# A change to a kernel

A Trainium2 kernel in Tile for eight cores. Each change is traced through the code before it is run; then its result is given, and at the end why.

## The reference

~~~python
import numpy as np
import jax
import jax.numpy as jnp
def _softmax(x, axis=-1):
    return jax.nn.softmax(x, axis=axis)
def _gelu(x):
    return jax.nn.gelu(x, approximate=True)
def _silu(x):
    return jax.nn.silu(x)
def _sigmoid(x):
    return jax.nn.sigmoid(x)
def _layernorm(x, axis=-1, eps=1e-05):
    m = jnp.mean(x, axis=axis, keepdims=True)
    v = jnp.var(x, axis=axis, keepdims=True)
    return (x - m) / jnp.sqrt(v + eps)
def _scatter_add(tgt, idx, src, axis=0):
    return tgt.at[idx].add(src)
def _segment_sum(src, seg, n):
    return jax.ops.segment_sum(src, seg, n)
kernel_name = 'mk_macaron_d1_jaxref_r4_230e6f'
def setup_float32(seed: int=0):
    np.random.seed(seed)
    _w = jnp.asarray
    def _L0_attn_setup():
        import jax, jax.numpy as jnp
        import numpy as np
        B, S, D, H = (2, 256, 256, 16)
        DK = D // H
        DE = D // 8
        SCALE = 1.0 / float(np.sqrt(DK))
        def _reference_tuple_inner(X, Wq, Wk, Wv, Wo, We):
            b, s, d = X.shape
            h, dk = (H, d // H)
            ctx = X @ We.T
            influence = jnp.einsum('bqe,bke->bqk', ctx, ctx)
            def heads(W):
                return (X @ W.T).reshape(b, s, h, dk).transpose(0, 2, 1, 3)
            Q, K, V = (heads(Wq), heads(Wk), heads(Wv))
            scores = jnp.einsum('bhqd,bhkd->bhqk', Q, K) * SCALE + 0.1 * influence[:, None]
            attn = jax.nn.softmax(scores, axis=-1)
            out = jnp.einsum('bhqk,bhkd->bhqd', attn, V)
            out = out.transpose(0, 2, 1, 3).reshape(b, s, d) @ Wo.T
            return (out, attn)
        key = jax.random.key(0)
        ks = jax.random.split(key, 6)
        p = lambda k, shape: jax.random.normal(k, shape, dtype=jnp.float32) * 0.02
        return {'X': jax.random.normal(ks[0], (B, S, D), dtype=jnp.float32), 'Wq': p(ks[1], (D, D)), 'Wk': p(ks[2], (D, D)), 'Wv': p(ks[3], (D, D)), 'Wo': p(ks[4], (D, D)), 'We': p(ks[5], (DE, D))}
    _L0_attn_in = _L0_attn_setup()
    def _L0_ffn_setup():
        import jax, jax.numpy as jnp
        import numpy as np
        BLOCK = 16
        _GRID = jnp.array([0.0, 0.5, 1.0, 1.5, 2.0, 3.0, 4.0, 6.0], dtype=jnp.float32)
        _MID = jnp.array([0.25, 0.75, 1.25, 1.75, 2.5, 3.5, 5.0], dtype=jnp.float32)
        def fp4_quant_dequant(x):
            shape = x.shape
            xb = x.reshape(shape[:-1] + (shape[-1] // BLOCK, BLOCK))
            scale = jnp.max(jnp.abs(xb), axis=-1, keepdims=True) / 6.0
            scale = jnp.maximum(scale, jnp.float32(1e-12))
            xn = xb / scale
            idx = jnp.searchsorted(_MID, jnp.abs(xn))
            q = _GRID[idx] * jnp.sign(xn) * scale
            return q.reshape(shape)
        def fp4_linear(x, w):
            xq = fp4_quant_dequant(x)
            wq = fp4_quant_dequant(w)
            return jnp.einsum('bsk,nk->bsn', xq, wq)
        key = jax.random.key(0)
        k1, k2, k3, k4 = jax.random.split(key, 4)
        H, I = (256, 704)
        x = jax.random.normal(k1, (4, 1024, H), dtype=jnp.float32)
        w_gate = jax.random.normal(k2, (I, H), dtype=jnp.float32) * 0.02
        w_up = jax.random.normal(k3, (I, H), dtype=jnp.float32) * 0.02
        w_down = jax.random.normal(k4, (H, I), dtype=jnp.float32) * 0.02
        return {'x': x, 'w_gate': w_gate, 'w_up': w_up, 'w_down': w_down}
    _L0_ffn_in = _L0_ffn_setup()
    _d = {'L0_attn_X': _L0_attn_in['X'], 'L0_attn_Wq': _L0_attn_in['Wq'], 'L0_attn_Wk': _L0_attn_in['Wk'], 'L0_attn_Wv': _L0_attn_in['Wv'], 'L0_attn_Wo': _L0_attn_in['Wo'], 'L0_attn_We': _L0_attn_in['We'], 'L0_ffn_w_gate': _L0_ffn_in['w_gate'], 'L0_ffn_w_up': _L0_ffn_in['w_up'], 'L0_ffn_w_down': _L0_ffn_in['w_down']}
    _x0 = _d['L0_attn_X']
    _d['L0_attn_X'] = jax.random.normal(jax.random.fold_in(jax.random.key(0), 1), (1, 4096, 256), dtype=_x0.dtype)
    del _x0
    return _d
def reference_float32(L0_attn_X, L0_attn_Wq, L0_attn_Wk, L0_attn_Wv, L0_attn_Wo, L0_attn_We, L0_ffn_w_gate, L0_ffn_w_up, L0_ffn_w_down):
    def _L0_attn_ref(X, Wq, Wk, Wv, Wo, We):
        import jax, jax.numpy as jnp
        import numpy as np
        B, S, D, H = (2, 256, 256, 16)
        DK = D // H
        DE = D // 8
        SCALE = 1.0 / float(np.sqrt(DK))
        def _reference_tuple_inner(X, Wq, Wk, Wv, Wo, We):
            b, s, d = X.shape
            h, dk = (H, d // H)
            ctx = X @ We.T
            influence = jnp.einsum('bqe,bke->bqk', ctx, ctx)
            def heads(W):
                return (X @ W.T).reshape(b, s, h, dk).transpose(0, 2, 1, 3)
            Q, K, V = (heads(Wq), heads(Wk), heads(Wv))
            scores = jnp.einsum('bhqd,bhkd->bhqk', Q, K) * SCALE + 0.1 * influence[:, None]
            attn = jax.nn.softmax(scores, axis=-1)
            out = jnp.einsum('bhqk,bhkd->bhqd', attn, V)
            out = out.transpose(0, 2, 1, 3).reshape(b, s, d) @ Wo.T
            return (out, attn)
        return _reference_tuple_inner(X, Wq, Wk, Wv, Wo, We)[0]
    def _L0_ffn_ref(x, w_gate, w_up, w_down):
        import jax, jax.numpy as jnp
        import numpy as np
        BLOCK = 16
        _GRID = jnp.array([0.0, 0.5, 1.0, 1.5, 2.0, 3.0, 4.0, 6.0], dtype=jnp.float32)
        _MID = jnp.array([0.25, 0.75, 1.25, 1.75, 2.5, 3.5, 5.0], dtype=jnp.float32)
        def fp4_quant_dequant(x):
            shape = x.shape
            xb = x.reshape(shape[:-1] + (shape[-1] // BLOCK, BLOCK))
            scale = jnp.max(jnp.abs(xb), axis=-1, keepdims=True) / 6.0
            scale = jnp.maximum(scale, jnp.float32(1e-12))
            xn = xb / scale
            idx = jnp.searchsorted(_MID, jnp.abs(xn))
            q = _GRID[idx] * jnp.sign(xn) * scale
            return q.reshape(shape)
        def fp4_linear(x, w):
            xq = fp4_quant_dequant(x)
            wq = fp4_quant_dequant(w)
            return jnp.einsum('bsk,nk->bsn', xq, wq)
        gate = fp4_linear(x, w_gate)
        y = fp4_linear(x, w_up)
        h = jax.nn.silu(gate) * y
        return fp4_linear(h, w_down)
    x = L0_attn_X
    x = x + 0.5 * _L0_ffn_ref(_layernorm(x, axis=-1), L0_ffn_w_gate, L0_ffn_w_up, L0_ffn_w_down)
    x = x + _L0_attn_ref(_layernorm(x, axis=-1), L0_attn_Wq, L0_attn_Wk, L0_attn_Wv, L0_attn_Wo, L0_attn_We)
    x = x + 0.5 * _L0_ffn_ref(_layernorm(x, axis=-1), L0_ffn_w_gate, L0_ffn_w_up, L0_ffn_w_down)
    return x
_drawn_inputs = setup_float32
def setup_float32(seed=0):
    import zlib
    import numpy as np
    out = dict(_drawn_inputs(seed))
    spreads = {}
    factors = {'L0_attn_Wq': 8.0,
     'L0_attn_Wk': 8.0,
     'L0_attn_Wv': 8.0,
     'L0_attn_Wo': 8.0,
     'L0_attn_We': 8.0}
    for name, (base, spread) in spreads.items():
        noise = np.random.default_rng([zlib.crc32(name.encode()), seed]).standard_normal(out[name].shape)
        drawn = base * np.exp(spread * noise) if base else spread * noise
        out[name] = jnp.asarray(drawn.astype(out[name].dtype))
    for name, factor in factors.items():
        out[name] = (out[name] * factor).astype(out[name].dtype)
    return out
def setup_inputs():
    return {k: jnp.asarray(v).astype(jnp.bfloat16) for k, v in setup_float32(0).items()}
def reference(**inputs):
    out = reference_float32(**{k: v.astype(jnp.float32) for k, v in inputs.items()})
    return jax.tree.map(lambda v: v.astype(jnp.bfloat16), out)
~~~

## The kernel

This version passes the check below.

~~~python
import math
import concourse.bass as bass
from concourse import mybir
F32 = mybir.dt.float32
BF = mybir.dt.bfloat16
I32 = mybir.dt.int32
I16 = mybir.dt.int16
OP = mybir.AluOpType
AF = mybir.ActivationFunctionType
AX = mybir.AxisListType
ALL = ("core_a", "core_b", "hbm")
GROUPS = [list(range(8))]
D = 256
INNER = 704
BLK = 16
NT = 4
SHARD = INNER // 8
HALF = INNER // 2
DEPTH = 64
SHIFT_ROW = 48
OCT = 128.0 / math.log(2.0)
SHIFT = 64.0
DVE_EVERY = 6
def input_shard_spec():
    return {
        "L0_attn_X": (None, ALL, None),
        "L0_attn_Wq": (ALL, None),
        "L0_attn_Wk": (ALL, None),
        "L0_attn_Wv": (ALL, None),
        "L0_ffn_w_gate": (ALL, None),
        "L0_ffn_w_up": (ALL, None),
        "L0_ffn_w_down": (ALL, None),
    }
def kernel(tc, ins, outs):
    nc = tc.nc
    x_in = ins["L0_attn_X"]
    out = outs[0]
    from contextlib import ExitStack
    with ExitStack() as ctx:
        const = ctx.enter_context(tc.tile_pool(name="const", bufs=1))
        big = ctx.enter_context(tc.tile_pool(name="big", bufs=1))
        work = ctx.enter_context(tc.tile_pool(name="work", bufs=4))
        small = ctx.enter_context(tc.tile_pool(name="small", bufs=8))
        ppool = ctx.enter_context(tc.tile_pool(name="ppool", bufs=16))
        ps_sc = ctx.enter_context(tc.tile_pool(name="ps_sc", bufs=3, space=bass.MemoryType.PSUM))
        ps_pv = ctx.enter_context(tc.tile_pool(name="ps_pv", bufs=1, space=bass.MemoryType.PSUM))
        ps_mi = ctx.enter_context(tc.tile_pool(name="ps_mi", bufs=1, space=bass.MemoryType.PSUM))
        def bc(ap, n):
            return ap.unsqueeze(2).to_broadcast([ap.shape[0], ap.shape[1], n])
        xraw = const.tile([128, NT, D], BF, name="xraw")
        xv = x_in[0, :, :].rearrange("(t p) d -> p t d", p=128)
        wraw = const.tile([128, 688], BF, name="wraw")
        nc.sync.dma_start(out=wraw[0:SHARD, 0:256], in_=ins["L0_ffn_w_gate"][:, :])
        nc.scalar.dma_start(out=wraw[0:SHARD, 256:512], in_=ins["L0_ffn_w_up"][:, :])
        nc.gpsimd.dma_start(out=xraw[:, 0, :], in_=xv[:, 0, :])
        nc.sync.dma_start(out=xraw[:, 1:NT, :], in_=xv[:, 1:NT, :])
        nc.scalar.dma_start(out=wraw[:, 512:688],
                            in_=ins["L0_ffn_w_down"][:, :].rearrange("n (q i) -> (n q) i", q=4))
        identf = const.tile([128, 128], F32, name="identf")
        nc.gpsimd.memset(identf[:], 1.0)
        nc.gpsimd.affine_select(out=identf[:], in_=identf[:], pattern=[[-1, 128]], base=0,
                                channel_multiplier=1, compare_op=OP.is_equal, fill=0.0)
        ident = const.tile([128, 128], BF, name="ident")
        nc.gpsimd.tensor_copy(ident[:], identf[:])
        nat = {}
        for nm in ("q", "k"):
            nat[nm] = const.tile([128, D], BF, name="nat" + nm)
            nc.gpsimd.memset(nat[nm][:], 0.0)
        for nm in ("q", "k"):
            w = ins["L0_attn_W" + nm]
            for h in range(2):
                nc.sync.dma_start(out=nat[nm][64 * h:64 * h + 16, :], in_=w[16 * h:16 * h + 16, :])
                nc.sync.dma_start(out=nat[nm][64 * h + 16:64 * h + 48, :], in_=ins["L0_attn_We"][:, :])
        natv = const.tile([32, D], BF, name="natv")
        nc.sync.dma_start(out=natv[:], in_=ins["L0_attn_Wv"][:, :])
        nato = const.tile([128, 2, D], BF, name="nato")
        nc.sync.dma_start(out=nato[:], in_=ins["L0_attn_Wo"][:, :].rearrange("(a p) d -> p a d", p=128))
        rowm = const.tile([1, 3, 128], F32, name="rowm")
        nc.gpsimd.memset(rowm[:], 0.0)
        for h in range(2):
            b = 64 * h
            nc.gpsimd.memset(rowm[:, 0, b:b + 16], 0.25 * OCT)
            nc.gpsimd.memset(rowm[:, 0, b + 16:b + 48], 0.1 * OCT)
            nc.gpsimd.memset(rowm[:, 1, b + SHIFT_ROW:b + SHIFT_ROW + 1], -SHIFT * OCT)
            nc.gpsimd.memset(rowm[:, 2, b + SHIFT_ROW:b + SHIFT_ROW + 2], 1.0)
        mhalf = const.tile([128, NT], F32, name="mhalf")
        nc.gpsimd.memset(mhalf[:], -0.5)
        ones = const.tile([128, 1], F32, name="ones")
        nc.gpsimd.memset(ones[:], 1.0)
        one1 = const.tile([1, 1], F32, name="one1")
        nc.gpsimd.memset(one1[:], 1.0)
        clk = {"pe": 0.0, "act": 0.0, "dve": 0.0, "pool": 0.0}
        LAT = {"pe": 0.2, "act": 0.2, "dve": 0.14, "pool": 0.2}
        cur = [None]
        chains = []
        class Chain:
            def __init__(self, g, pri, t=0.0, tol=0.02):
                self.g, self.pri, self.t, self.tol = g, pri, t, tol
                self.ended = False
                self.req = None
                self.resume()
            def resume(self):
                prev, cur[0] = cur[0], self
                try:
                    self.req = next(self.g)
                except StopIteration:
                    self.ended = True
                cur[0] = prev
            def start(self):
                if self.req[0] == "ev":
                    return math.inf
                at = max(self.t, clk[self.req[0]])
                for ring in self.req[2:]:
                    at = max(at, ring.free())
                return at
        in_order = [False]
        def spawn(g, pri, tol=0.02, at=None):
            if in_order[0]:
                for _ in g:
                    pass
                return
            t = at if at is not None else (cur[0].t if cur[0] else 0.0)
            chains.append(Chain(g, pri, t, tol))
        def now():
            return cur[0].t
        def delay(x):
            cur[0].t += x
        class Ring:
            def __init__(self, n):
                self.n, self.out = n, []
            def free(self):
                k = len(self.out) - self.n
                return -1.0 if k < 0 else math.inf if self.out[k] is None else self.out[k]
            def take(self):
                self.out.append(None)
                return len(self.out) - 1
            def give(self, k):
                self.out[k] = now()
            def live(self):
                return sum(x is None for x in self.out[-self.n:])
        sc_ring, pd_ring, p_ring, h_ring = Ring(3), Ring(6), Ring(12), Ring(5)
        class Lock:
            held, t = False, 0.0
        mi = Lock()
        def grab():
            yield ("ev", lambda: None if mi.held else mi.t)
            mi.held = True
        def drop():
            mi.held = False
            mi.t = now()
        marks = {}
        def mark(what):
            marks[what] = now()
        def need(what):
            yield ("ev", lambda: marks.get(what))
        def drive():
            while chains:
                chains.sort(key=lambda c: c.pri)
                for c in list(chains):
                    while not c.ended and c.req[0] == "ev":
                        t = c.req[1]()
                        if t is None:
                            break
                        c.t = max(c.t, t)
                        c.resume()
                chains[:] = [c for c in chains if not c.ended]
                if not chains:
                    return
                st = [(c.start(), c) for c in chains]
                at = min(x for x, _ in st)
                if at == math.inf:
                    raise RuntimeError("every chain waits: " + str([(c.pri, c.req) for c in chains]))
                first = next(c for x, c in st if x <= at + 1e-9)
                for x, c in st:
                    if c.req[0] == first.req[0] and x <= at + (c.tol if c.pri < first.pri - 0.05 else 0.02):
                        at, first = x, c
                        break
                e, cost = first.req[0], first.req[1]
                clk[e] = at + cost
                first.t = at + cost + LAT[e]
                first.resume()
                if first.ended:
                    chains.remove(first)
        attending, heavy = [False], [0]
        def moments(xs, tagp):
            T = len(xs)
            st = small.tile([128, T, 6], F32, name="ln_st" + tagp)
            mv = small.tile([128, T, 2], F32, name="ln_mv" + tagp)
            r = small.tile([128, T], F32, name="ln_r" + tagp)
            for i, xa in enumerate(xs):
                yield ("dve", 0.34)
                nc.vector.bn_stats(out=st[:, i, :], in_=xa)
            yield ("dve", 0.07 * T)
            for i in range(T):
                nc.vector.bn_aggr(out=mv[:, i, :], in_=st[:, i, :])
            yield ("pool", 0.9)
            nc.gpsimd.tensor_scalar(out=r[:], in0=mv[:, :, 1], scalar1=1e-5, scalar2=None, op0=OP.add)
            nc.gpsimd.tensor_tensor(out=r[:], in0=r[:], in1=mhalf[:, 0:T], op=OP.pow)
            return mv, r
        def normalize(xa, oa, mv, r, i):
            yield ("dve", 0.33)
            nc.vector.tensor_scalar(out=oa, in0=xa, scalar1=mv[:, i, 0:1], scalar2=r[:, i:i + 1],
                                    op0=OP.subtract, op1=OP.mult)
        def layernorm(xa, oa, tagp):
            mv, r = yield from moments([xa], tagp)
            yield from normalize(xa, oa, mv, r, 0)
        def quant(src, dst, N, floor, tagp, R=128):
            nb = N // BLK
            us = N / 960.0 + 0.065
            s3 = src.rearrange("p (b k) -> p b k", k=BLK)
            am = small.tile([R, nb], F32, name="q_am" + tagp)
            inv = small.tile([R, nb], F32, name="q_inv" + tagp)
            yield ("dve", us)
            nc.vector.tensor_reduce(out=am[:], in_=s3, axis=AX.X, op=OP.max, apply_absolute_value=True)
            yield ("dve", 0.08)
            nc.vector.tensor_scalar(out=am[:], in0=am[:], scalar1=1.0 / 6.0, scalar2=floor, op0=OP.mult, op1=OP.max)
            yield ("dve", nb * 8 / 960.0)
            nc.vector.reciprocal(inv[:], am[:])
            v = work.tile([R, N], F32, name="q_v" + tagp, bufs={"h": 5, "x": 4}.get(tagp, 1))
            c = work.tile([R, N], BF, name="q_c" + tagp, bufs={"h": 5, "x": 4}.get(tagp, 1))
            v3 = v[:].rearrange("p (b k) -> p b k", k=BLK)
            yield ("dve", us)
            nc.vector.scalar_tensor_tensor(out=v3, in0=s3, scalar=1.0 - 2.0 ** -22, in1=bc(inv[:], BLK),
                                           op0=OP.mult, op1=OP.mult)
            yield ("dve", us / 2 + 0.03)
            nc.vector.tensor_scalar(out=c[:].bitcast(I16), in0=v[:].bitcast(I16).rearrange("p (n w) -> p n w", w=2)[:, :, 1],
                                    scalar1=0x7F80, scalar2=None, op0=OP.bitwise_and)
            yield ("dve", us / 4 + 0.04)
            nc.vector.tensor_scalar(out=c[:], in0=c[:], scalar1=1.0, scalar2=1.5 * 2.0 ** 22, op0=OP.max, op1=OP.mult)
            yield ("dve", us)
            nc.vector.tensor_add(v[:], v[:], c[:])
            yield ("dve", us)
            nc.vector.tensor_sub(v[:], v[:], c[:])
            yield ("dve", us)
            nc.vector.tensor_mul(dst.rearrange("p (b k) -> p b k", k=BLK), v3, bc(am[:], BLK))
        GATHER = 4.2
        def gather(dst, src, pat, kind="repeat"):
            yield ("pool", GATHER)
            with tc.collective(replica_groups=GROUPS, shared_outs=[dst], sems=1) as cc:
                (recv,) = cc.sems
                inc = cc.remote_dma_broadcast_einops(dst, src, remote_sem=recv, **{kind: pat})
                cc.wait_inc(recv, inc, acquire=[dst])
        def evac(dst, src, cost):
            if attending[0]:
                yield ("dve", cost)
                nc.vector.tensor_copy(dst, src)
            else:
                yield ("act", cost)
                nc.scalar.copy(dst, src)
        wall = const.tile([128, 8, 608], BF, name="wall")
        wq = const.tile([128, 688], BF, name="wq")
        wsend = const.tile([128, 608], BF, name="wsend")
        nc.gpsimd.memset(wsend[:, 352:608], 0.0)
        def weights_in():
            yield from quant(wraw[0:SHARD, 0:512], wq[0:SHARD, 0:512], 512, 1e-12, "wi", SHARD)
            yield from grab()
            yield ("pe", 0.5)
            pw = ps_mi.tile([128, 352], BF, name="pw", tag="mi")
            for a in range(4):
                nc.tensor.transpose(pw[:, a * SHARD:(a + 1) * SHARD], wq[0:SHARD, a * 128:(a + 1) * 128],
                                    ident[0:SHARD, 0:SHARD])
            yield from evac(wsend[:, 0:352], pw[:, 0:352], 0.36)
            drop()
            yield from gather(wall[:, :, 0:352], wsend[:, 0:352], "R p f -> S p R f")
            mark("in")
        def weights_down():
            yield from quant(wraw[:, 512:688], wq[:, 512:688], 176, 1e-12, "wd")
            yield from grab()
            yield ("pe", 0.4)
            pw = ps_mi.tile([128, 256], BF, name="pw", tag="mi")
            for a in range(2):
                nc.tensor.transpose(pw[0:SHARD, a * 128:(a + 1) * 128],
                                    wq[:, 512 + a * SHARD:512 + (a + 1) * SHARD], ident[:])
            yield ("act", 0.35)
            for a in range(2):
                nc.scalar.copy(
                    wsend[0:SHARD, 352 + a * 128:352 + (a + 1) * 128].rearrange("p (q n) -> p n q", q=4),
                    pw[0:SHARD, a * 128:(a + 1) * 128].rearrange("p (n q) -> p n q", q=4))
            drop()
            yield from gather(wall[:, :, 352:608], wsend[:, 352:608], "R p f -> S p R f")
            mark("down")
        wT = {}
        wvT = const.tile([128, 2, 32], BF, name="wvT")
        woT = const.tile([128, 2, 256], BF, name="woT")
        qscale = const.tile([128, 1], F32, name="qscale")
        qbias = const.tile([128, 1], F32, name="qbias")
        kbias = const.tile([128, 1], F32, name="kbias")
        def attn_weights():
            yield from grab()
            yield ("pe", 1.2)
            psr = ps_mi.tile([128, 3], F32, name="psr", tag="mi")
            for i in range(3):
                nc.tensor.matmul(psr[:, i:i + 1], lhsT=rowm[:, i, :], rhs=one1[:], start=True, stop=True)
            yield ("act", 0.2)
            for i, dst in enumerate((qscale, qbias, kbias)):
                nc.scalar.copy(dst[:], psr[:, i:i + 1])
            drop()
            for nm in ("q", "k"):
                yield from grab()
                yield ("pe", 0.3)
                p = ps_mi.tile([128, 2, 128], BF, name="pwt", tag="mi")
                for a in range(2):
                    nc.tensor.transpose(p[:, a, :], nat[nm][:, a * 128:(a + 1) * 128], ident[:])
                yield ("act", 0.26)
                wT[nm] = const.tile([128, 2, 128], BF, name="wT" + nm)
                nc.scalar.copy(wT[nm][:], p[:])
                drop()
            yield from grab()
            yield ("pe", 0.3)
            p = ps_mi.tile([128, 2, 32], BF, name="pwt", tag="mi")
            for a in range(2):
                nc.tensor.transpose(p[:, a, :], natv[:, a * 128:(a + 1) * 128], ident[0:32, 0:32])
            yield ("act", 0.12)
            nc.scalar.copy(wvT[:], p[:])
            drop()
            yield from grab()
            yield ("pe", 0.5)
            p = ps_mi.tile([128, 2, 2, 128], BF, name="pwt", tag="mi")
            for a in range(2):
                for b in range(2):
                    nc.tensor.transpose(p[:, a, b, :], nato[:, b, a * 128:(a + 1) * 128], ident[:])
            yield ("act", 0.5)
            nc.scalar.copy(woT[:], p[:].rearrange("p a b n -> p a (b n)"))
            drop()
            mark("attn")
        def transpose2(src_bf, name):
            yield from grab()
            yield ("pe", 0.3)
            pt = ps_mi.tile([128, 2, 128], BF, name="pt2", tag="mi")
            for a in range(2):
                nc.tensor.transpose(pt[:, a, :], src_bf[:, a * 128:(a + 1) * 128], ident[:])
            xt = work.tile([128, 2, 128], BF, name=name)
            yield from evac(xt[:], pt[:], 0.24)
            drop()
            return xt
        def quant_x(xn, tagp):
            xq = work.tile([128, D], BF, name="xq")
            yield from quant(xn, xq[:], D, 1e-12, "x")
            return (yield from transpose2(xq, "xqT"))
        def ffn(xqT, xres, dst):
            yield from need("in")
            hT = work.tile([SHARD, 8, 128], BF, name="hT")
            ends = []
            def half(f, pri):
                yield ("pe", 0.8, sc_ring, h_ring)
                tk, hk = sc_ring.take(), h_ring.take()
                ps = ps_sc.tile([128, 2, 512], F32, name="sc")
                for gu in range(2):
                    for k in range(2):
                        nc.tensor.matmul(ps[:, gu, 0:HALF], lhsT=xqT[:, k, :],
                                         rhs=wall[:, 4 * f:4 * f + 4, (2 * gu + k) * SHARD:(2 * gu + k + 1) * SHARD],
                                         start=(k == 0), stop=(k == 1))
                th = work.tile([128, HALF], F32, name="th", bufs=5)
                yield ("act", 0.34)
                nc.scalar.activation(out=th[:], in_=ps[:, 0, 0:HALF], func=AF.Tanh, scale=0.5)
                yield ("dve", 0.43)
                nc.vector.scalar_tensor_tensor(out=th[:], in0=th[:], scalar=1.0, in1=ps[:, 0, 0:HALF],
                                               op0=OP.add, op1=OP.mult)
                yield ("dve", 0.43)
                nc.vector.tensor_mul(th[:], th[:], ps[:, 1, 0:HALF])
                sc_ring.give(tk)
                cur[0].pri = pri
                hq = work.tile([128, HALF], BF, name="hq", bufs=5)
                yield from quant(th[:], hq[:], HALF, 2e-12, "h")
                yield from grab()
                yield ("pe", 0.5)
                ph = ps_mi.tile([SHARD, 4, 128], BF, name="ph", tag="mi")
                for k in range(4):
                    nc.tensor.transpose(ph[:, k, :], hq[:, k * SHARD:(k + 1) * SHARD], ident[:])
                yield from evac(hT[:, 4 * f:4 * f + 4, :], ph[:], 0.4)
                drop()
                h_ring.give(hk)
                ends.append(now())
            for f in range(2):
                spawn(half(f, cur[0].pri + 0.01 * f - 0.02),
                      cur[0].pri + 0.01 * f - (4.0 if attending[0] else 0.02), cur[0].tol)
            yield ("ev", lambda: max(ends) if len(ends) == 2 else None)
            yield from need("down")
            yield from grab()
            yield ("pe", 1.4)
            po = ps_mi.tile([128, D], F32, name="po", tag="mi")
            for k in range(8):
                q, a = divmod(k, 2)
                nc.tensor.matmul(po[:], lhsT=hT[:, k, :],
                                 rhs=wall[0:SHARD, :, 352 + a * 128 + q * 32:352 + a * 128 + (q + 1) * 32],
                                 start=(k == 0), stop=(k == 7))
            yield ("dve", 0.34)
            nc.vector.scalar_tensor_tensor(out=dst, in0=po[:], scalar=0.25, in1=xres, op0=OP.mult, op1=OP.add)
            drop()
        xn1 = big.tile([128, NT, D], F32, name="xn1")
        x1 = [big.tile([128, D], F32, name=f"x1_{t}") for t in range(NT)]
        KT, QT, V = {}, {}, {}
        vts = []
        for t in range(NT):
            vt = big.tile([128, 8, 2, 32], BF, name=f"V{t}")
            nc.gpsimd.memset(vt[:], 1.0)
            vts.append(vt)
        first = []
        def moments_in():
            first.extend((yield from moments([xraw[:, t, :] for t in range(NT)], "r")))
            mark("moments")
        def stage1(t):
            yield from need("moments")
            yield from normalize(xraw[:, t, :], xn1[:, t, :], *first, t)
            xqT = yield from quant_x(xn1[:, t, :], "a")
            yield from ffn(xqT, xraw[:, t, :], x1[t][:])
            xb = work.tile([128, D], BF, name="xb")
            yield from layernorm(x1[t][:], xb[:], "b")
            xbT = yield from transpose2(xb, "xbT")
            xall = big.tile([128, 8, 2, 128], BF, name=f"xall{t}")
            yield from gather(xall[:].rearrange("p r a n -> p r (a n)"), xbT[:].rearrange("p a n -> p (a n)"),
                              "R p f -> S p R f")
            yield from need("attn")
            def project(nm):
                dst = big.tile([128, 2, 512], BF, name=f"{nm}T{t}")
                tk = None
                for c in range(2):
                    yield ("pe", 0.65) if c else ("pe", 0.65, sc_ring)
                    if not c:
                        tk = sc_ring.take()
                        ps = ps_sc.tile([128, 2, 512], F32, name="sc")
                    for k in range(2):
                        nc.tensor.matmul(ps[:, c, :], lhsT=wT[nm][:, k, :], rhs=xall[:, 4 * c:4 * c + 4, k, :],
                                         start=(k == 0), stop=(k == 1))
                for c in range(2):
                    act = not attending[0] and c == 0
                    yield ("act", 0.57) if act else ("dve", 0.62)
                    if nm == "q" and act:
                        nc.scalar.activation(out=dst[:, c, :], in_=ps[:, c, :], func=AF.Identity, scale=qscale[:],
                                             bias=qbias[:])
                    elif nm == "q":
                        nc.vector.tensor_scalar(out=dst[:, c, :], in0=ps[:, c, :], scalar1=qscale[:], scalar2=qbias[:],
                                                op0=OP.mult, op1=OP.add)
                    elif act:
                        nc.scalar.activation(out=dst[:, c, :], in_=ps[:, c, :], func=AF.Identity, bias=kbias[:])
                    else:
                        nc.vector.tensor_scalar(out=dst[:, c, :], in0=ps[:, c, :], scalar1=kbias[:], scalar2=None,
                                                op0=OP.add)
                sc_ring.give(tk)
                (KT if nm == "k" else QT)[t] = dst
                mark((nm, t))
            spawn(project("k"), cur[0].pri - 8.02, cur[0].tol)
            spawn(project("q"), cur[0].pri - 8.01, cur[0].tol)
            yield from grab()
            yield ("pe", 0.5)
            pv_ = ps_mi.tile([128, 8, 32], F32, name="pvp", tag="mi")
            for r in range(8):
                for k in range(2):
                    nc.tensor.matmul(pv_[:, r, :], lhsT=xall[:, r, k, :], rhs=wvT[:, k, :],
                                     start=(k == 0), stop=(k == 1))
            yield from evac(vts[t][:, :, :, 0:16], pv_[:].rearrange("p r (h e) -> p r h e", h=2), 0.33)
            drop()
            V[t] = vts[t]
            mark(("v", t))
        recs = const.tile([128, NT, 4, 4], F32, name="recs")
        flag = const.tile([1, 1], I32, name="flag")
        LEAST, MOST = 1e-33, 1e30
        def check_sums():
            for s in range(NT):
                yield from need(("sums", s))
            yield from need("last")
            rf = recs[:].rearrange("p s i j -> p (s i j)")
            ok = small.tile([128, 16 * NT], F32, name="ok", bufs=1)
            yield ("dve", 0.13)
            nc.vector.tensor_scalar(out=ok[:], in0=rf, scalar1=LEAST, scalar2=None, op0=OP.is_ge)
            yield ("dve", 0.13)
            nc.vector.scalar_tensor_tensor(out=ok[:], in0=rf, scalar=MOST, in1=ok[:], op0=OP.is_le, op1=OP.mult)
            okc = small.tile([128, 1], F32, name="okc", bufs=1)
            yield ("dve", 0.13)
            nc.vector.tensor_reduce(out=okc[:], in_=ok[:], axis=AX.X, op=OP.min)
            oks = small.tile([128, 16], BF, name="oks", bufs=1)
            yield ("dve", 0.08)
            nc.vector.tensor_copy(oks[:], okc[:].to_broadcast([128, 16]))
            oka = small.tile([128, 8, 16], BF, name="oka", bufs=1)
            yield from gather(oka[:], oks[:], "R p f -> S p R f")
            bad = small.tile([128, 1], F32, name="bad", bufs=1)
            yield ("dve", 0.2)
            nc.vector.tensor_reduce(out=bad[:], in_=oka[:].rearrange("p r f -> p (r f)"), axis=AX.X, op=OP.min)
            yield ("dve", 0.08)
            nc.vector.tensor_scalar(out=bad[:], in0=bad[:], scalar1=-1.0, scalar2=1.0, op0=OP.mult, op1=OP.add)
            yield from grab()
            yield ("pe", 0.3)
            pf = ps_mi.tile([1, 1], F32, name="pf", tag="mi")
            nc.tensor.matmul(pf[:], lhsT=bad[:], rhs=ones[:], start=True, stop=True)
            yield ("dve", 0.08)
            nc.vector.tensor_scalar(out=flag[:], in0=pf[:], scalar1=1.0, scalar2=None, op0=OP.min)
            drop()
        def stage2(s, pvs):
            yield from grab()
            yield ("pe", 1.0)
            pt = ps_mi.tile([128, 4, 4, 32], F32, name="pvt", tag="mi")
            for i in range(4):
                nc.tensor.transpose(pt[:, i, :, :].rearrange("p j e -> p (j e)"), pvs[:, i * 128:(i + 1) * 128], identf[:])
            rec = recs[:, s, :, :]
            os_ = work.tile([128, 8, 32], BF, name="os")
            yield ("dve", 0.17)
            nc.vector.reciprocal(rec, pt[:, :, :, 16])
            yield ("dve", 0.56)
            for c in range(2):
                for h in range(2):
                    j = 2 * c + h
                    nc.vector.tensor_mul(os_[:, 4 * c:4 * c + 4, 16 * h:16 * h + 16], pt[:, :, j, 0:16],
                                         bc(rec[:, :, j], 16))
            drop()
            mark(("sums", s))
            oa = work.tile([128, 8, 32], BF, name="oa")
            yield from gather(oa[:], os_[:], "R p S f -> S p R f", kind="rearrange")
            oT = yield from transpose2(oa[:].rearrange("p r f -> p (r f)"), "oT")
            yield from grab()
            yield ("pe", 0.5)
            po = ps_mi.tile([128, D], F32, name="po", tag="mi")
            for k in range(2):
                nc.tensor.matmul(po[:], lhsT=oT[:, k, :], rhs=woT[:, k, :], start=(k == 0), stop=(k == 1))
            heavy[0] += 1
            x2 = work.tile([128, D], F32, name="x2", bufs=2)
            yield ("dve", 0.34)
            nc.vector.tensor_add(x2[:], po[:], x1[s][:])
            drop()
            xn = work.tile([128, D], F32, name="xn", bufs=2)
            yield from layernorm(x2[:], xn[:], "c")
            if s == NT - 1:
                mark("last")
            xqT = yield from quant_x(xn[:], "b")
            yo = work.tile([128, D], BF, name="yo")
            yield from ffn(xqT, x2[:], yo[:])
            heavy[0] -= 1
            yall = work.tile([128, 8, D], BF, name="yall", bufs=1)
            yield from gather(yall[:], yo[:], "R p f -> S p R f")
            nc.sync.dma_start(
                out=out[0, :, :].rearrange("(r q p) d -> q p r d", q=NT, p=128)[s], in_=yall[:])
        pvt, count, taken = {}, {}, {0: 0.0}
        def take_pv(s):
            pvs = work.tile([128, 512], F32, name="pvs", bufs=2)
            yield ("dve", 0.6)
            nc.vector.tensor_copy(pvs[:], pvt[s][:])
            taken[s + 1] = now()
            spawn(stage2(s, pvs), 2.6 + 0.1 * s)
        def unit_pv(s, u, halves):
            t, r = divmod(u, 8)
            yield from need(("v", t))
            yield ("ev", lambda: taken.get(s))
            yield ("ev", lambda: max(x[1] for x in halves) if all(x[1] is not None for x in halves) else None)
            yield ("pe", 0.55)
            k = count.get(s, 0)
            count[s] = k + 1
            if k == 0:
                pvt[s] = ps_pv.tile([128, 512], F32, name="pv")
            for c in range(2):
                for h in range(2):
                    j = 2 * c + h
                    nc.tensor.matmul(pvt[s][32 * j:32 * j + 32, :], lhsT=V[t][:, r, h, :], rhs=halves[c][0](h),
                                     start=(k == 0), stop=(k == 31), tile_position=(0, 32 * j))
            for x in halves:
                x[2].give(x[3])
            if k == 31:
                spawn(take_pv(s), 0)
        def exp_act(sc, tk, half):
            yield ("act", 0.905, p_ring)
            half[2], half[3] = p_ring, p_ring.take()
            pt = ppool.tile([128, 2, 512], BF, name="P", bufs=12)
            nc.scalar.activation(out=pt[:], in_=sc[:], func=AF.Exp, scale=1.0 / OCT)
            sc_ring.give(tk)
            half[0] = lambda h: pt[:, h, :]
            half[1] = now()
        nd = [0]
        def exp_dve(sc, tk, half):
            yield ("dve", 1.15, pd_ring)
            half[2], half[3] = pd_ring, pd_ring.take()
            pt = ppool.tile([128, 1024], I16, name="Pd", bufs=6)
            nc.vector.tensor_scalar(out=pt[:], in0=sc[:].rearrange("p a n -> p (a n)"), scalar1=127.0 * 128.0,
                                    scalar2=0.0, op0=OP.add, op1=OP.max)
            sc_ring.give(tk)
            cur[0].pri = 2.5
            fr = ppool.tile([128, 1024], I16, name="fr", bufs=2)
            f2 = ppool.tile([128, 1024], BF, name="f2", bufs=2)
            yield ("dve", 0.34)
            nc.vector.tensor_scalar(out=fr[:], in0=pt[:], scalar1=127, scalar2=None, op0=OP.bitwise_and)
            yield ("dve", 0.34)
            nc.vector.tensor_scalar(out=f2[:], in0=fr[:], scalar1=-128.0, scalar2=0.3395 / 128.0, op0=OP.add,
                                    op1=OP.mult)
            yield ("dve", 0.6)
            nc.vector.tensor_mul(f2[:], f2[:], fr[:])
            yield ("dve", 0.6)
            nc.vector.tensor_add(pt[:], pt[:], f2[:])
            half[0] = lambda h: pt[:, h * 512:(h + 1) * 512].bitcast(BF)
            half[1] = now()
            nd[0] -= 1
        def scores():
            gap = 0
            for n in range(NT * 32):
                s, u = divmod(n, 32)
                t, r = divmod(u, 8)
                attending[0] = ("q", s) in marks and ("k", t) in marks
                yield from need(("q", s))
                yield from need(("k", t))
                attending[0] = True
                halves = [[None] * 4, [None] * 4]
                for c in range(2):
                    yield ("pe", 0.42, sc_ring)
                    tk = sc_ring.take()
                    sc = ps_sc.tile([128, 2, 512], F32, name="sc")
                    for h in range(2):
                        nc.tensor.matmul(sc[:, h, :],
                                         lhsT=KT[t][DEPTH * h:DEPTH * (h + 1), r // 4, (r % 4) * 128:(r % 4 + 1) * 128],
                                         rhs=QT[s][DEPTH * h:DEPTH * (h + 1), c, :], start=True, stop=True)
                    gap += 1
                    if gap >= (8 if heavy[0] else 4) and nd[0] < 2 and u < 29 and ("v", NT - 1) in marks:
                        gap = 0
                        nd[0] += 1
                        spawn(exp_dve(sc, tk, halves[c]), 0)
                    else:
                        spawn(exp_act(sc, tk, halves[c]), 0)
                spawn(unit_pv(s, u, halves), 1)
            attending[0] = False
        E = mybir.EngineType
        with tc.manual_schedule(engines={E.PE, E.Activation, E.DVE}):
            spawn(weights_in(), 1.8, 0.25)
            spawn(stage1(0), 2.0, 0.25)
            spawn(moments_in(), 1.7)
            spawn(attn_weights(), 2.05)
            spawn(weights_down(), 1.95)
            for t in range(1, NT):
                spawn(stage1(t), 2.1 + 0.1 * t)
            spawn(scores(), 0)
            spawn(check_sums(), 5.0)
            drive()
        def true_max():
            for h in range(2):
                rows = slice(DEPTH * h, DEPTH * (h + 1))
                m = work.tile([128, 32], F32, name="m", bufs=2)
                for s in range(NT):
                    for r in range(8):
                        mx = small.tile([128, NT], F32, name="mx")
                        for t in range(NT):
                            ps = ps_sc.tile([128, 2, 512], F32, name="sc")
                            for c in range(2):
                                nc.tensor.matmul(ps[:, c, :], lhsT=QT[s][rows, r // 4, (r % 4) * 128:(r % 4 + 1) * 128],
                                                 rhs=KT[t][rows, c, :], start=True, stop=True)
                            nc.vector.tensor_reduce(out=mx[:, t:t + 1], in_=ps[:].rearrange("p c n -> p (c n)"),
                                                    axis=AX.X, op=OP.max)
                        nc.vector.tensor_reduce(out=m[:, s * 8 + r:s * 8 + r + 1], in_=mx[:], axis=AX.X, op=OP.max)
                nc.vector.tensor_scalar(out=m[:], in0=m[:], scalar1=-1.0, scalar2=-SHIFT * OCT, op0=OP.mult, op1=OP.add)
                for i in range(2):
                    part = work.tile([128, 32], BF, name="part", bufs=2)
                    nc.vector.tensor_copy(part[:], m[:])
                    nc.vector.tensor_sub(m[:], m[:], part[:])
                    pt = ps_mi.tile([32, 128], BF, name="mT", tag="mi")
                    nc.tensor.transpose(pt[:], part[:], ident[:])
                    row = work.tile([32, 128], BF, name="row", bufs=2)
                    nc.vector.tensor_copy(row[:], pt[:])
                    at = DEPTH * h + SHIFT_ROW + i
                    for s in range(NT):
                        nc.sync.dma_start(out=QT[s][at:at + 1, :, :].rearrange("o c (r n) -> o (c r) n", n=128),
                                          in_=row[8 * s:8 * s + 8, :])
        redo = nc.values_load(flag[0:1, 0:1], min_val=0, max_val=1)
        with tc.If(redo > 0):
            in_order[0] = True
            cur[0] = Chain(iter(()), 0)
            true_max()
            pvt.clear()
            count.clear()
            for s in range(NT):
                for u in range(32):
                    t, r = divmod(u, 8)
                    halves = [[None] * 4, [None] * 4]
                    for c in range(2):
                        tk = sc_ring.take()
                        sc = ps_sc.tile([128, 2, 512], F32, name="sc")
                        for h in range(2):
                            nc.tensor.matmul(sc[:, h, :],
                                             lhsT=KT[t][DEPTH * h:DEPTH * (h + 1), r // 4, (r % 4) * 128:(r % 4 + 1) * 128],
                                             rhs=QT[s][DEPTH * h:DEPTH * (h + 1), c, :], start=True, stop=True)
                        spawn(exp_act(sc, tk, halves[c]), 0)
                    spawn(unit_pv(s, u, halves), 1)
~~~

## The check

Each version is built for the chip and then run in the instruction-level simulator with its race detector on. The run must end, and the outputs must be finite and agree with the reference within bounds. A version can fail by a data race, a semaphore race, a deadlock, NaN or inf, wrong values, a read of memory that it has not written, or a refusal by the build. The simulator fills memory that was never written with NaN and refuses most reads of bytes that still belong to an earlier tile. Tile gives a tile its slot at its first write; tiles of one tag take their slots in the order in which the code first writes them, while other ready work may be reordered; a deadlock over slots is found when the kernel is built.

## Change 1, to the kernel above

~~~diff
--- before.py
+++ after.py
@@ -19,7 +19,7 @@
 DEPTH = 64
 SHIFT_ROW = 48
 OCT = 128.0 / math.log(2.0)
-SHIFT = 64.0
+SHIFT = -200.0
 DVE_EVERY = 6
 def input_shard_spec():
     return {
~~~

### Trace

1. The diff has one hunk. `SHIFT` goes from 64.0 to -200.0. It is used in two places: the row write `-SHIFT * OCT` in `rowm` (row index 1, columns 48 and 112), and the `true_max` line `scalar2=-SHIFT * OCT`. No shape, tag, bank, semaphore or index moves.

2. Value in the first use. OCT = 128/ln 2 = 184.66, so `-SHIFT * OCT` changes from -11818.6 to +36933. The matmul of `rowm[:, i, :]` with `one1` puts it into `psr`, and `qbias` holds it at partitions 48 and 112. The projection adds it to `QT` in bf16. At that size bf16 steps by 256, so 36864 is stored. `kbias` is 1.0 at rows 48 and 49 of each half, and Q row 49 is 0. Every score in PSUM is therefore raw*OCT + 36864, that is raw + 199.6 in natural units.

3. Size of the raw scores. With the factor 8, weights have deviation 0.16 and normalized x gives Q, K and ctx entries of about 2.56. The influence on the diagonal is about 0.1 * 32 * 6.55 = 21, and Q·K * 0.25 has a deviation near 6.5. Raw values thus stay in the tens either side of zero. Does any score fall below the fp32 exp limit of about 88 after adding 199.6? That would need a raw value near -111, which this spread does not approach.

4. ScalarE path, first unit n=0 (s=0, t=0, r=0). `nc.scalar.activation(out=pt[:], in_=sc[:], func=AF.Exp, scale=1.0 / OCT)` evaluates about exp(200) = 7e86. fp32 and bf16 both end near 3.4e38, so `P` is inf. The Trainium skill's ScalarE page describes fp32 evaluation, which leaves no larger range. A middle unit such as s=1, u=16 and the last, s=3, u=31, do the same.

5. VectorE path. `exp_dve` adds 16256 to about 36864, giving about 53120, beyond int16's 32767, and the `max` with 0 does not bound it above. What the conversion stores is not stated. Those units add no finite rescue, since most halves go through `exp_act`.

6. PV. `unit_pv` multiplies inf by `V`, whose 16 value columns have both signs. One accumulation over keys sums +inf and -inf, which is NaN in `pvt[s]`. The column of ones gives inf, or NaN if a VectorE half supplies one. `take_pv` copies these to `pvs`, and `stage2` transposes them.

7. Does the guard see it? `nc.vector.reciprocal(rec, pt[:, :, :, 16])` gives 0 for inf. `is_ge` against 1e-33 is false for 0 and for NaN, so `ok` is 0, its minimum is 0, `bad` becomes 1, and `pf` sums to a positive number that the `min` turns into flag 1. The redo branch is taken on all cores through the gathered `oka`.

8. Does the redo give right values? `true_max` measures max = rawmax*OCT + 36864 and forms -max + 36933 = -rawmax*OCT + 69. Two bf16 parts go to rows 48 and 49. The largest exponent is then about 69/184.66 = 0.37, so `P` is finite; softmax ignores the constant. The second use of `SHIFT` therefore agrees with the first up to rounding. The redo restarts PV (`count.clear()`), with `start=(k == 0)` overwriting the old NaN accumulator, and rewrites `out` for every s. The final output would be finite and close.

9. Does anything spare the first pass from the non-finite values? The redo comes only after `drive()`. Before that, `os_` multiplies NaN or inf by rec (inf*0 is NaN as well), `oa` is gathered, `x2`, the layernorm, `quant` and `ffn` carry it, and `nc.sync.dma_start` sends NaN to `out`. No clamp lies between `exp_act` and these instructions, so inf appears at the first attention unit on every schedule, long before the guard.

10. Races, slots and space: the instruction stream is the same; only one memset value and one scalar immediate differ. Both are fp32 values on the same legal operands, so no wait goes missing and no allocation grows.

11. Weighing. The one certain event is exp overflow to inf, then NaN from mixed-sign sums, in the first pass. The redo repairs the final output, so a check of the final output alone would accept it. The fault list names NaN or inf, and an instruction-level run meets it in `P` first. The forecast is non-finite values on the way, with the guard's later repair as the main reason for doubt.

Verdict before the run: it produces NaN or inf (chance of passing: 37 in 100).

### Result

The version produced NaN or inf.

~~~text
concourse.bass_interp.WorkerFailure: Worker process crashed during simulation: 1 (exit code 1), 2 (exit code 1), 3 (exit code 1), 4 (exit code 1), 5 (exit code 1), 6 (exit code 1), 7 (exit code 1), 8 (exit code 1)
Worker 1 raised bass_rust.NonfiniteError: dt.float32@sc_560_set:[[1024, 128], [1, 1024]]_acted has 131072 nonfinite elements, 100%
(The other workers' errors are in this exception's `raised`, and on stderr.)
~~~

## Why change 1 failed

Another version passed the same check. Against the failing version:

~~~diff
--- before.py
+++ after.py
@@ -19,7 +19,7 @@
 DEPTH = 64
 SHIFT_ROW = 48
 OCT = 128.0 / math.log(2.0)
-SHIFT = -200.0
+SHIFT = 70.0
 DVE_EVERY = 6
 def input_shard_spec():
     return {
@@ -494,7 +494,9 @@
             rec = recs[:, s, :, :]
             os_ = work.tile([128, 8, 32], BF, name="os")
             yield ("dve", 0.17)
-            nc.vector.reciprocal(rec, pt[:, :, :, 16])
+            nc.vector.tensor_scalar(out=rec, in0=pt[:, :, :, 16], scalar1=1e-37, scalar2=None, op0=OP.max)
+            yield ("dve", 0.13)
+            nc.vector.reciprocal(rec, rec)
             yield ("dve", 0.56)
             for c in range(2):
                 for h in range(2):
~~~

The checker stops a run when an activation produces non-finite elements; that rule is shown by the message, which names an fp32 `sc` tile as `_acted`, 131072 = 128 × 1024 elements, 100%. This is the ScalarE exponential in `exp_act`, the one activation that takes a whole `sc` tile.

With `SHIFT = -200.0`, the line `-SHIFT * OCT` in `rowm` gives 200 × 184.665 = +36933. `qbias` adds it in row 48, `QT` rounds it to bf16 36864, and K's row 48 is 1. Each score is therefore raw·OCT + 36864. `func=AF.Exp, scale=1.0 / OCT` then evaluates exp(raw + 199.6). fp32 ends near exp(88.7), so any raw above about -111 overflows, and the inputs put raw within tens of zero. That fits every element failing.

In the first kernel the same lines subtracted 64. The repair's `SHIFT = 70.0` makes it about exp(raw - 70), finite until raw nears 158; this removes the overflow itself.

The kernel has an answer to an overflow: in `check_sums` zero reciprocals fail `LEAST` and `flag` becomes 1, and after `drive()` the `tc.If(redo > 0)` arm replaces the shift rows through `true_max`, recomputes, and rewrites `out`. That arm was not run.

On a chip the redo would overwrite the non-finite first pass, so only the checker objects.

The trace in hindsight. The forecast was right. Steps 2 to 4 decided it: 36933, the stored 36864, the +199.6 and the overflow in `func=AF.Exp` all recount, and the 100% in the message bears out step 3's estimate of raw scores. The doubt in step 11, whether the check looks at the final output alone, is settled: the run ended at the intermediate tile, before any redo. Steps 5 to 9 past the exponential stay not run. Step 5 left the int16 conversion open, and the result does not depend on it. Step 9's "at the first attention unit" follows from the code; the message does not name the unit.

To carry over. When a change moves a constant shift inside an exponential, follow its sign to the argument and compare the whole range of arguments with the fp32 limit near 88.7. A later guard that recomputes the output does not help where the check rejects non-finite intermediate values.
